# A change to a kernel

A Trainium2 kernel in Tile for eight cores. Each change is traced through the code before it is run; then its result is given, and at the end why.

## The inputs

From the reference program:

~~~python
kernel_name = 'mk_adj_preln_d4_adj_128_38d3dd'
~~~

The reference program's inputs, by name, type and shape, before any split over the cores:

~~~text
x: bfloat16 [64, 256, 128]
adj: bfloat16 [256, 256]
L0_gnn_b_lin: bfloat16 [256]
L0_gnn_a: bfloat16 [256]
L1_gnn_Wi: bfloat16 [128, 128]
L1_gnn_bi: bfloat16 [128]
L1_gnn_We: bfloat16 [256, 1]
L1_gnn_be: bfloat16 [1]
L1_gnn_Wn: bfloat16 [256, 128]
L1_gnn_bn: bfloat16 [128]
L1_gnn_Wm: bfloat16 [256, 128]
L1_gnn_bm: bfloat16 [128]
L2_gnn_q: bfloat16 [128, 128]
L2_gnn_k: bfloat16 [128, 128]
L2_gnn_v: bfloat16 [128, 128]
L3_gnn_w3_w: bfloat16 [128, 256]
L3_gnn_w3_b: bfloat16 [128]
L3_gnn_u3_w: bfloat16 [128, 128]
L3_gnn_u3_b: bfloat16 [128]
L3_gnn_w4_w: bfloat16 [128, 256]
L3_gnn_w4_b: bfloat16 [128]
L3_gnn_w5_w: bfloat16 [128, 256]
L3_gnn_w5_b: bfloat16 [128]
L3_gnn_u5_w: bfloat16 [128, 128]
L3_gnn_u5_b: bfloat16 [128]
~~~

## The kernel

This version passes the check below.

~~~python
import concourse.bass as bass
from concourse import mybir
ALU = mybir.AluOpType
AF = mybir.ActivationFunctionType
AX = mybir.AxisListType
BF = mybir.dt.bfloat16
F32 = mybir.dt.float32
NB = 8
def input_shard_spec():
    return {"x": (("core_a", "core_b", "hbm"), None, None)}
class K:
    pass
def load_weights(k, ins):
    nc, sb = k.nc, k.const
    k.adj = sb.tile([128, 2, 256], BF, name="adj")
    nc.sync.dma_start(out=k.adj[:], in_=ins["adj"][:, :].rearrange("(t p) m -> p t m", p=128))
    k.xin = sb.tile([128, 16, 128], BF, name="xin")
    xr = ins["x"][:, :, :].rearrange("b (t p) d -> p (b t) d", p=128)
    for q in range(4):
        eng = nc.sync if q % 2 == 0 else nc.scalar
        eng.dma_start(out=k.xin[:, 4 * q : 4 * q + 4, :], in_=xr[:, 4 * q : 4 * q + 4, :])
    def col(name, n):
        t = sb.tile([128, n], BF, name="c_" + name)
        nc.gpsimd.dma_start(out=t[:], in_=ins[name][:].rearrange("(c p) -> p c", p=128))
        return t
    def mat(name, chunks):
        t = sb.tile([128, chunks, ins[name].shape[1]], BF, name="m_" + name)
        nc.sync.dma_start(out=t[:], in_=ins[name][:, :].rearrange("(c p) m -> p c m", p=128))
        return t
    def row(name):
        t = sb.tile([1, 128], BF, name="r_" + name)
        nc.gpsimd.dma_start(out=t[:], in_=ins[name][:].rearrange("(o m) -> o m", o=1))
        return t
    k.blin = col("L0_gnn_b_lin", 2)
    k.a = col("L0_gnn_a", 2)
    k.Wi = mat("L1_gnn_Wi", 1)
    k.We = mat("L1_gnn_We", 2)
    k.Wn = mat("L1_gnn_Wn", 2)
    k.Wm = mat("L1_gnn_Wm", 2)
    k.bi = row("L1_gnn_bi")
    k.bn = row("L1_gnn_bn")
    k.bm = row("L1_gnn_bm")
    k.be = sb.tile([128, 1], BF, name="be")
    nc.gpsimd.dma_start(out=k.be[:], in_=ins["L1_gnn_be"][:].rearrange("(o m) -> o m", o=1).to_broadcast([128, 1]))
    k.q = mat("L2_gnn_q", 1)
    k.k = mat("L2_gnn_k", 1)
    k.v = mat("L2_gnn_v", 1)
    k.w3 = mat("L3_gnn_w3_w", 1)
    k.w4 = mat("L3_gnn_w4_w", 1)
    k.w5 = mat("L3_gnn_w5_w", 1)
    k.u3 = mat("L3_gnn_u3_w", 1)
    k.u5 = mat("L3_gnn_u5_w", 1)
    k.b3 = [col("L3_gnn_" + n, 1) for n in ("w3_b", "u3_b", "w4_b", "w5_b", "u5_b")]
def prep(k):
    nc, sb = k.nc, k.const
    k.ident = sb.tile([128, 128], BF, name="ident")
    nc.gpsimd.memset(k.ident[:], 1.0)
    nc.gpsimd.affine_select(out=k.ident[:], in_=k.ident[:], compare_op=ALU.is_equal, fill=0.0, base=0, pattern=[[-1, 128]], channel_multiplier=1)
    k.id125 = sb.tile([128, 128], BF, name="id125")
    nc.vector.tensor_scalar(k.id125[:], k.ident[:], 1.25, None, op0=ALU.mult)
    k.ones = sb.tile([128, 256], BF, name="ones")
    nc.vector.memset(k.ones[:], 1.0)
    k.mhalf = sb.tile([128, 16], F32, name="mhalf")
    nc.vector.memset(k.mhalf[:], -0.5)
    def transp(src_aps, name):
        n = len(src_aps)
        ps = k.gps([128, n, 128], BF)
        for i, s in enumerate(src_aps):
            nc.tensor.transpose(ps[:, i, :], s, k.ident[:])
        t = sb.tile([128, n, 128], BF, name=name)
        nc.vector.tensor_copy(t[:], ps[:])
        return t
    a = k.adj
    t = transp([a[:, 0, 0:128], a[:, 1, 0:128], a[:, 0, 128:256], a[:, 1, 128:256]], "adjT")
    k.adjT = t[:].rearrange("p (t s) n -> p t (s n)", t=2)
    k.maskT = sb.tile([128, 2, 256], BF, name="maskT")
    mt = sb.tile([128, 2, 256], F32, name="mt")
    nc.vector.tensor_scalar(mt[:], k.adjT, 0.0, 0.0025, op0=ALU.is_equal, op1=ALU.mult)
    nc.vector.scalar_tensor_tensor(k.maskT[:], k.adjT, 0.5, mt[:], op0=ALU.mult, op1=ALU.add)
    k.Z = sb.tile([128, 2, 63], BF, name="Z")
    nc.vector.memset(k.Z[:], 0.0)
    nc.vector.tensor_copy(k.Z[:, :, 31:32], k.a[:].unsqueeze(2))
    k.nblin = sb.tile([128, 2], F32, name="nblin")
    nc.vector.tensor_scalar(k.nblin[:], k.blin[:], -1.0, None, op0=ALU.mult)
    k.qab = sb.tile([128, 2, 128], BF, name="qab")
    nc.vector.tensor_scalar(k.qab[:], k.a[:].unsqueeze(2).to_broadcast([128, 2, 128]), 0.25, None, op0=ALU.mult)
    k.We1 = sb.tile([128, 256], BF, name="We1")
    nc.vector.tensor_copy(k.We1[:], k.We[:, 0, 0:1].to_broadcast([128, 256]))
    k.We2 = sb.tile([128, 128], BF, name="We2")
    nc.vector.tensor_copy(k.We2[:], k.We[:, 1, 0:1].to_broadcast([128, 128]))
    k.beh = sb.tile([128, 1], F32, name="beh")
    nc.vector.tensor_scalar(k.beh[:], k.be[:], 0.5, None, op0=ALU.mult)
    qk = transp([k.q[:, 0, :], k.k[:, 0, :]], "qkT")
    gp = k.gps([128, 128], F32)
    nc.tensor.matmul(gp[:], qk[:, 0, :], qk[:, 1, :], start=True, stop=True)
    k.G = sb.tile([128, 128], BF, name="G")
    nc.vector.tensor_copy(k.G[:], gp[:])
    k.WT = sb.tile([128, 3, 128], BF, name="WT")
    for i, w in enumerate((k.w3, k.w4, k.w5)):
        ps = k.gps([128, 128], F32)
        nc.tensor.matmul(ps[:], w[:, 0, 0:128], k.ident[:], start=True, stop=False)
        nc.tensor.matmul(ps[:], w[:, 0, 128:256], k.ident[:], start=False, stop=True)
        nc.vector.tensor_copy(k.WT[:, i, :], ps[:])
    ut = transp([k.u3[:, 0, :], k.u5[:, 0, :]], "UT")
    k.U3T = ut[:, 0, :]
    k.U5h = sb.tile([128, 128], BF, name="U5h")
    nc.vector.tensor_scalar(k.U5h[:], ut[:, 1, :], 0.5, None, op0=ALU.mult)
    k.bz = sb.tile([128, 3], F32, name="bz")
    b = k.b3
    nc.vector.tensor_tensor(k.bz[:, 0:1], b[0][:], b[1][:], op=ALU.add)
    nc.vector.tensor_tensor(k.bz[:, 1:2], b[2][:], b[1][:], op=ALU.add)
    nc.vector.tensor_tensor(k.bz[:, 2:3], b[3][:], b[4][:], op=ALU.add)
    nc.vector.tensor_scalar(k.bz[:, 0:2], k.bz[:, 0:2], 0.5, None, op0=ALU.mult)
    k.X = [sb.tile([128, 2, 128], F32, name=f"X{b}") for b in range(NB)]
    for b in range(NB):
        nc.vector.tensor_scalar(k.X[b][:], k.xin[:, 2 * b : 2 * b + 2, :], 0.5, None, op0=ALU.add)
def layernorm(k, b, h_out):
    nc, sp = k.nc, k.small
    X = k.X[b]
    st = sp.tile([128, 2, 6], F32, tag="st", name="st")
    mv = sp.tile([128, 2, 2], F32, tag="mv", name="mv")
    for t in range(2):
        nc.vector.bn_stats(st[:, t, :], X[:, t, :])
    for t in range(2):
        nc.vector.bn_aggr(mv[:, t, :], st[:, t, :])
    rs = sp.tile([128, 2], F32, tag="rs", name="rs")
    nc.gpsimd.tensor_scalar(rs[:], mv[:, :, 1], 1e-5, None, op0=ALU.add)
    nc.gpsimd.tensor_tensor(rs[:], rs[:], k.mhalf[:, 0:2], op=ALU.pow)
    nm = sp.tile([128, 2], F32, tag="nm", name="nm")
    nc.vector.scalar_tensor_tensor(nm[:], mv[:, :, 0], -1.0, rs[:], op0=ALU.mult, op1=ALU.mult)
    for t in range(2):
        nc.scalar.activation(h_out[:, t, :], X[:, t, :], AF.Relu, bias=nm[:, t : t + 1], scale=rs[:, t : t + 1])
def to_feat(k, h, tag, cp):
    nc = k.nc
    ps = k.gps([128, 2, 128], BF)
    for t in range(2):
        nc.tensor.transpose(ps[:, t, :], h[:, t, :], k.ident[:])
    o = k.work.tile([128, 256], BF, tag=tag, name=tag)
    cp(o[:], ps[:].rearrange("p t n -> p (t n)"))
    return o
def stage0(k, b):
    nc, wk, sp = k.nc, k.work, k.small
    h = wk.tile([128, 2, 128], BF, tag="h0", name="h0")
    layernorm(k, b, h)
    hT = to_feat(k, h, "h0T", nc.vector.tensor_copy)
    W1T, W2T = k.adjT[:, 0, :], k.adjT[:, 1, :]
    v = wk.tile([128, 2, 256], BF, tag="v", name="v")
    nu = wk.tile([128, 2, 256, 2], BF, tag="nu", name="nu")
    for c in range(2):
        ps = k.gps([128, 2, 256], F32)
        nc.tensor.matmul(ps[:, 0, :], W1T[:, c * 128 : c * 128 + 128], hT[:], start=True, stop=True)
        nc.tensor.matmul(ps[:, 1, :], W2T[:, c * 128 : c * 128 + 128], hT[:], start=True, stop=True)
        nc.vector.tensor_copy(v[:, c, :], ps[:, 1, :])
        nc.scalar.activation(
            nu[:, c, :, :].rearrange("p (r k) d -> p r k d", k=8),
            ps[:, 0, :].rearrange("p (k r) -> p r k", k=8).unsqueeze(3).to_broadcast([128, 32, 8, 2]),
            AF.Identity, bias=k.nblin[:, c : c + 1], scale=-1.0)
    E = k.eps.tile([128, 2, 256], F32, tag="E", name="E")
    Ef = E[:].rearrange("p t j -> p (t j)")
    nc.tensor.matmul(Ef, k.id125[:], k.adj[:].rearrange("p t j -> p (t j)"), start=True, stop=True)
    for c in range(2):
        nc.tensor.matmul(Ef, k.qab[:, c, :], v[:, c, :].unsqueeze(1).to_broadcast([128, 2, 256]), start=False, stop=True, skip_group_check=True)
    R = 2
    for c in range(2):
        for r0 in range(0, 32, R):
            M = k.mpool.tile([128, R * 8, 256], BF, tag="M", name="M")
            nc.vector.tensor_tensor(
                M[:].rearrange("p i (j d) -> p i j d", d=2),
                v[:, c, :].rearrange("p (j d) -> p j d", d=2).unsqueeze(1).to_broadcast([128, R * 8, 128, 2]),
                nu[:, c, r0 * 8 : r0 * 8 + R * 8, :].unsqueeze(2).to_broadcast([128, R * 8, 128, 2]),
                op=ALU.max)
            Mv = M[:].rearrange("p (r t g) j -> p r g t j", t=2, g=4)
            for r in range(r0, r0 + R):
                for g in range(4):
                    nc.tensor.matmul(
                        E[32 * g : 32 * g + 32, :, :], k.Z[:, c, 31 - r : 63 - r], Mv[:, r - r0, g, :, :],
                        start=False, stop=True, tile_position=(0, 32 * g), skip_group_check=True)
    mx = sp.tile([128, 2], F32, tag="mx", name="mx")
    nc.vector.reduce_max(mx[:], E[:], axis=AX.X)
    nc.vector.tensor_scalar(mx[:], mx[:], -0.8, None, op0=ALU.mult)
    P = wk.tile([128, 2, 256], BF, tag="P", name="P")
    sm = sp.tile([128, 2], F32, tag="sm", name="sm")
    for t in range(2):
        nc.scalar.activation(P[:, t, :], E[:, t, :], AF.Exp, bias=mx[:, t : t + 1], scale=0.8, accum_out=sm[:, t : t + 1])
    nc.vector.reciprocal(sm[:], sm[:])
    nc.vector.tensor_scalar(sm[:], sm[:], 0.5, None, op0=ALU.mult)
    pp = k.gps([128, 2, 256], BF)
    for tj in range(2):
        for ti in range(2):
            nc.tensor.transpose(pp[:, tj, ti * 128 : ti * 128 + 128], P[:, ti, tj * 128 : tj * 128 + 128], k.ident[:])
    PT = wk.tile([128, 2, 256], BF, tag="PT", name="PT")
    nc.vector.tensor_copy(PT[:], pp[:])
    O = k.gps([128, 2, 128], F32)
    for ti in range(2):
        for tj in range(2):
            nc.tensor.matmul(O[:, ti, :], PT[:, tj, ti * 128 : ti * 128 + 128], h[:, tj, :], start=(tj == 0), stop=(tj == 1))
    T = wk.tile([128, 2, 128], F32, tag="T0", name="T0")
    for t in range(2):
        nc.scalar.activation(T[:, t, :], O[:, t, :], AF.Tanh, scale=sm[:, t : t + 1])
    nc.vector.scalar_tensor_tensor(k.X[b][:], T[:], 0.5, k.X[b][:], op0=ALU.mult, op1=ALU.add)
def elu(k, out, z):
    nc, wk = k.nc, k.work
    m = wk.tile([128, 256], F32, tag="elm", name="elm")
    nc.vector.tensor_scalar(m[:], z, 0.0, None, op0=ALU.min)
    nc.scalar.activation(m[:], m[:], AF.Exp)
    nc.vector.scalar_tensor_tensor(out, m[:], -1.0, z, op0=ALU.add, op1=ALU.max)
def stage1(k, b):
    nc, wk = k.nc, k.work
    h = wk.tile([128, 2, 128], BF, tag="h1", name="h1")
    layernorm(k, b, h)
    hT = to_feat(k, h, "h1T", nc.vector.tensor_copy)
    z = k.gps([128, 256], F32)
    nc.tensor.matmul(z[:], k.bi[:], k.ones[0:1, :], start=True, stop=False)
    nc.tensor.matmul(z[:], k.Wi[:, 0, :], hT[:], start=False, stop=True)
    xhT = wk.tile([128, 256], BF, tag="xhT", name="xhT")
    elu(k, xhT[:], z[:])
    ps = k.gps([128, 2, 128], BF)
    for t in range(2):
        nc.tensor.transpose(ps[:, t, :], xhT[:, t * 128 : t * 128 + 128], k.ident[:])
    xh = wk.tile([128, 2, 128], BF, tag="xh", name="xh")
    nc.vector.tensor_copy(xh[:], ps[:])
    S = k.gps([128, 2, 256], F32)
    for t in range(2):
        nc.tensor.matmul(S[:, t, :], k.We2[:], xhT[:], start=True, stop=False)
        nc.tensor.matmul(S[:, t, :], xhT[:, t * 128 : t * 128 + 128], k.We1[:], start=False, stop=True)
    tt = wk.tile([128, 2, 256], F32, tag="tt", name="tt")
    nc.scalar.activation(tt[:], S[:], AF.Tanh, bias=k.beh[:], scale=0.5)
    eT = wk.tile([128, 2, 256], BF, tag="eT", name="eT")
    nc.vector.scalar_tensor_tensor(eT[:], tt[:], 1.0, k.maskT[:], op0=ALU.add, op1=ALU.mult)
    ag = k.gps([128, 2, 256], F32)
    for t in range(2):
        nc.tensor.matmul(ag[:, 0, :], xh[:, t, :], eT[:, t, :], start=(t == 0), stop=(t == 1))
    for t in range(2):
        nc.tensor.matmul(ag[:, 1, :], k.ones[:, 0:128], eT[:, t, :], start=(t == 0), stop=(t == 1))
    agT = wk.tile([128, 256], BF, tag="agT", name="agT")
    nc.scalar.activation(agT[:], ag[:, 0, :], AF.Copy)
    spT = wk.tile([128, 256], BF, tag="spT", name="spT")
    nc.vector.tensor_tensor(spT[:], ag[:, 1, :], xhT[:], op=ALU.mult)
    z2 = k.gps([128, 256], F32)
    nc.tensor.matmul(z2[:], k.bn[:], k.ones[0:1, :], start=True, stop=False)
    nc.tensor.matmul(z2[:], k.Wn[:, 0, :], agT[:], start=False, stop=False)
    nc.tensor.matmul(z2[:], k.Wn[:, 1, :], spT[:], start=False, stop=True)
    rT = wk.tile([128, 256], BF, tag="rT", name="rT")
    elu(k, rT[:], z2[:])
    y = k.gps([128, 2, 128], F32)
    for t in range(2):
        s = slice(t * 128, t * 128 + 128)
        nc.tensor.matmul(y[:, t, :], k.ones[0:1, 0:128], k.bm[:], start=True, stop=False)
        nc.tensor.matmul(y[:, t, :], xhT[:, s], k.Wm[:, 1, :], start=False, stop=False)
        nc.tensor.matmul(y[:, t, :], rT[:, s], k.Wm[:, 0, :], start=False, stop=True)
    nc.vector.tensor_tensor(k.X[b][:], y[:], k.X[b][:], op=ALU.add)
def stage2(k, b):
    nc, wk, sp = k.nc, k.work, k.small
    h = wk.tile([128, 2, 128], BF, tag="h2", name="h2")
    layernorm(k, b, h)
    hT = to_feat(k, h, "h2T", nc.vector.tensor_copy)
    g = k.gps([128, 256], F32)
    nc.tensor.matmul(g[:], k.G[:], hT[:], start=True, stop=True)
    hv = k.gps([128, 2, 128], F32)
    for t in range(2):
        nc.tensor.matmul(hv[:, t, :], hT[:, t * 128 : t * 128 + 128], k.v[:, 0, :], start=True, stop=True)
    gT = wk.tile([128, 256], BF, tag="gT", name="gT")
    nc.vector.tensor_copy(gT[:], g[:])
    hvs = wk.tile([128, 2, 129], BF, tag="hvs", name="hvs")
    nc.vector.memset(hvs[:, :, 128:129], 1.0)
    nc.scalar.activation(hvs[:, :, 0:128], hv[:], AF.Copy)
    S = k.gps([128, 2, 256], F32)
    for t in range(2):
        nc.tensor.matmul(S[:, t, :], hT[:, t * 128 : t * 128 + 128], gT[:], start=True, stop=True)
    tt = wk.tile([128, 2, 256], F32, tag="tt2", name="tt2")
    nc.scalar.activation(tt[:], S[:], AF.Tanh, scale=1.0 / (8.0 * 128.0 ** 0.5))
    ex = wk.tile([128, 2, 256], BF, tag="ex", name="ex")
    nc.scalar.activation(ex[:], tt[:], AF.Exp, scale=8.0)
    at = wk.tile([128, 2, 256], BF, tag="at", name="at")
    nc.vector.tensor_tensor(at[:], ex[:], k.adjT, op=ALU.mult)
    y = k.gps([128, 2, 129], F32)
    for ti in range(2):
        for tj in range(2):
            nc.tensor.matmul(y[:, ti, :], at[:, tj, ti * 128 : ti * 128 + 128], hvs[:, tj, :], start=(tj == 0), stop=(tj == 1))
    rc = sp.tile([128, 2], F32, tag="rc", name="rc")
    nc.vector.reciprocal(rc[:], y[:, :, 128])
    for t in range(2):
        nc.vector.scalar_tensor_tensor(k.X[b][:, t, :], y[:, t, 0:128], rc[:, t : t + 1], k.X[b][:, t, :], op0=ALU.mult, op1=ALU.add)
def stage3(k, p):
    nc, wk = k.nc, k.work
    h = k.st3.tile([128, 4, 128], BF, tag="h3", name="h3")
    hT = k.st3.tile([128, 512], BF, tag="h3T", name="h3T")
    for i in range(2):
        layernorm(k, 2 * p + i, h[:, 2 * i : 2 * i + 2, :])
    ps = k.gps([128, 4, 128], BF)
    for t in range(4):
        nc.tensor.transpose(ps[:, t, :], h[:, t, :], k.ident[:])
    nc.vector.tensor_copy(hT[:], ps[:].rearrange("p t n -> p (t n)"))
    for step in range(5):
        mps = k.gps([128, 2, 256], F32)
        for i in range(2):
            for t in range(2):
                nc.tensor.matmul(mps[:, i, :], h[:, 2 * i + t, :], k.adjT[:, t, :], start=(t == 0), stop=(t == 1))
        mT = wk.tile([128, 512], BF, tag="mT", name="mT")
        nc.scalar.activation(mT[:], mps[:].rearrange("p i n -> p (i n)"), AF.Copy)
        tz = []
        for w in (1, 0):
            zp = k.gps([128, 512], F32)
            nc.tensor.matmul(zp[:], k.U3T, hT[:], start=True, stop=False)
            nc.tensor.matmul(zp[:], k.WT[:, w, :], mT[:], start=False, stop=True)
            t_ = wk.tile([128, 512], BF, tag=f"tz{w}", name=f"tz{w}")
            nc.scalar.activation(t_[:], zp[:], AF.Tanh, bias=k.bz[:, w : w + 1], scale=0.5)
            tz.append(t_)
        tr, tzz = tz
        q = wk.tile([128, 512], BF, tag="q", name="q")
        nc.vector.tensor_tensor(q[:], tr[:], hT[:], op=ALU.mult)
        hp = k.gps([128, 512], F32)
        nc.tensor.matmul(hp[:], k.WT[:, 2, :], mT[:], start=True, stop=False)
        nc.tensor.matmul(hp[:], k.U5h[:], hT[:], start=False, stop=False)
        nc.tensor.matmul(hp[:], k.U5h[:], q[:], start=False, stop=True)
        hv = wk.tile([128, 512], BF, tag="hv", name="hv")
        nc.scalar.activation(hv[:], hp[:], AF.Tanh, bias=k.bz[:, 2:3])
        nc.vector.tensor_scalar(tzz[:], tzz[:], 0.5, 0.5, op0=ALU.mult, op1=ALU.add)
        nc.vector.tensor_tensor(hv[:], hv[:], hT[:], op=ALU.subtract)
        nc.vector.tensor_tensor(hv[:], tzz[:], hv[:], op=ALU.mult)
        hT2 = k.st3.tile([128, 512], BF, tag="h3T", name="h3T")
        nc.vector.tensor_tensor(hT2[:], hT[:], hv[:], op=ALU.add)
        hT = hT2
        ps = k.gps([128, 4, 128], BF)
        for t in range(4):
            nc.tensor.transpose(ps[:, t, :], hT[:, t * 128 : t * 128 + 128], k.ident[:])
        if step < 4:
            h = k.st3.tile([128, 4, 128], BF, tag="h3", name="h3")
            nc.vector.tensor_copy(h[:], ps[:])
    y = k.const.tile([128, 512], BF, name=f"y{p}")
    for i in range(2):
        nc.vector.tensor_tensor(y[:].rearrange("p (t d) -> p t d", d=128)[:, 2 * i : 2 * i + 2, :], ps[:, 2 * i : 2 * i + 2, :], k.X[2 * p + i][:], op=ALU.add)
    return y
def gather(k, p, y, out):
    nc, tc = k.nc, k.tc
    ev = k.const.tile([128, 8, 512], BF, name=f"ev{p}")
    with tc.collective(replica_groups=[list(range(8))], shared_outs=[ev[:]], sems=1) as cc:
        (recv,) = cc.sems
        inc = cc.remote_dma_broadcast_einops(ev[:], y[:], remote_sem=recv, repeat="R p f -> S p R f")
        cc.wait_inc(recv, inc, acquire=[ev[:]])
    ov = out[:, :, :].rearrange("(r q i) (t p) d -> q p r (i t) d", r=8, q=4, i=2, p=128)
    for r in range(8):
        eng = nc.sync if r % 2 == 0 else nc.scalar
        eng.dma_start(out=ov[p][:, r, :, :], in_=ev[:, r, :].rearrange("p (a d) -> p a d", d=128))
def kernel(tc, ins, outs):
    k = K()
    k.tc, k.nc = tc, tc.nc
    with (
        tc.tile_pool(name="const", bufs=1) as k.const,
        tc.tile_pool(name="work", bufs=2) as k.work,
        tc.tile_pool(name="st3", bufs=5) as k.st3,
        tc.tile_pool(name="small", bufs=6) as k.small,
        tc.tile_pool(name="mp", bufs=4) as k.mpool,
        tc.psum_pool(name="eps", bufs=2) as k.eps,
        tc.psum_pool(name="gps", bufs=6) as gpool,
    ):
        k.gps = lambda shape, dt: gpool.tile(shape, dt, tag="g", name="g")
        load_weights(k, ins)
        prep(k)
        for b in range(NB):
            stage0(k, b)
        for b in range(NB):
            stage1(k, b)
        for b in range(NB):
            stage2(k, b)
        for p in range(4):
            y = stage3(k, p)
            gather(k, p, y, outs[0])
~~~

## The check

Each version is built for the chip and then run in the instruction-level simulator with its race detector on. The run must end, and the outputs must be finite and agree with the reference within bounds. A version can fail by a data race, a semaphore race, a deadlock, NaN or inf, wrong values, a read of memory that it has not written, or a refusal by the build. The simulator fills memory that was never written with NaN and refuses most reads of bytes that still belong to an earlier tile. Tile gives a tile its slot at its first write; tiles of one tag take their slots in the order in which the code first writes them, while other ready work may be reordered; a deadlock over slots is found when the kernel is built.

## Change 1, to the kernel above

~~~diff
--- before.py
+++ after.py
@@ -6,6 +6,9 @@
 BF = mybir.dt.bfloat16
 F32 = mybir.dt.float32
 NB = 8
+FALLBACK_OVER = 128
+N_ACT = 11
+N_POOL = [3, 3, 3, 3, 3, 3, 3, 3]
 def input_shard_spec():
     return {"x": (("core_a", "core_b", "hbm"), None, None)}
 class K:
@@ -35,7 +38,7 @@
     k.a = col("L0_gnn_a", 2)
     k.Wi = mat("L1_gnn_Wi", 1)
     k.We = mat("L1_gnn_We", 2)
-    k.Wn = mat("L1_gnn_Wn", 2)
+    k.Wnn = mat("L1_gnn_Wn", 2)
     k.Wm = mat("L1_gnn_Wm", 2)
     k.bi = row("L1_gnn_bi")
     k.bn = row("L1_gnn_bn")
@@ -51,7 +54,16 @@
     k.u3 = mat("L3_gnn_u3_w", 1)
     k.u5 = mat("L3_gnn_u5_w", 1)
     k.b3 = [col("L3_gnn_" + n, 1) for n in ("w3_b", "u3_b", "w4_b", "w5_b", "u5_b")]
-def prep(k):
+def transp(k, src_aps, name):
+    nc = k.nc
+    n = len(src_aps)
+    ps = k.gps([128, n, 128], BF)
+    for i, s in enumerate(src_aps):
+        nc.tensor.transpose(ps[:, i, :], s, k.ident[:])
+    t = k.const.tile([128, n, 128], BF, name=name)
+    nc.vector.tensor_copy(t[:], ps[:])
+    return t
+def prep0(k):
     nc, sb = k.nc, k.const
     k.ident = sb.tile([128, 128], BF, name="ident")
     nc.gpsimd.memset(k.ident[:], 1.0)
@@ -62,35 +74,44 @@
     nc.vector.memset(k.ones[:], 1.0)
     k.mhalf = sb.tile([128, 16], F32, name="mhalf")
     nc.vector.memset(k.mhalf[:], -0.5)
-    def transp(src_aps, name):
-        n = len(src_aps)
-        ps = k.gps([128, n, 128], BF)
-        for i, s in enumerate(src_aps):
-            nc.tensor.transpose(ps[:, i, :], s, k.ident[:])
-        t = sb.tile([128, n, 128], BF, name=name)
-        nc.vector.tensor_copy(t[:], ps[:])
-        return t
     a = k.adj
-    t = transp([a[:, 0, 0:128], a[:, 1, 0:128], a[:, 0, 128:256], a[:, 1, 128:256]], "adjT")
+    t = transp(k, [a[:, 0, 0:128], a[:, 1, 0:128], a[:, 0, 128:256], a[:, 1, 128:256]], "adjT")
     k.adjT = t[:].rearrange("p (t s) n -> p t (s n)", t=2)
+    k.Wp = sb.tile([128, 2, 256], BF, name="Wp")
+    nc.vector.tensor_scalar(k.Wp[:], k.adjT, 0.0, None, op0=ALU.max)
+    k.Wn = sb.tile([128, 2, 256], BF, name="Wn_")
+    nc.vector.tensor_scalar(k.Wn[:], k.adjT, 0.0, -1.0, op0=ALU.min, op1=ALU.mult)
+    k.D = sb.tile([128, 128], BF, name="D")
+    nc.vector.tensor_copy(k.D[:], k.ident[:])
+    nc.vector.tensor_tensor(k.D[:, 1:128], k.ident[:, 1:128], k.ident[:, 0:127], op=ALU.subtract)
+    k.tri = sb.tile([128, 128], BF, name="tri")
+    nc.gpsimd.memset(k.tri[:], 1.0)
+    nc.gpsimd.affine_select(out=k.tri[:], in_=k.tri[:], compare_op=ALU.is_gt, fill=0.0, base=0, pattern=[[1, 128]], channel_multiplier=-1)
+    k.iota = sb.tile([128, 256], F32, name="iota")
+    nc.gpsimd.iota(k.iota[:], pattern=[[1, 256]], base=0, channel_multiplier=0, allow_small_or_imprecise_dtypes=True)
+    k.eidx = sb.tile([128, 2], F32, name="eidx")
+    nc.gpsimd.iota(k.eidx[:], pattern=[[128, 2]], base=0, channel_multiplier=1, allow_small_or_imprecise_dtypes=True)
+    k.Z = sb.tile([128, 2, 63], BF, name="Z")
+    nc.vector.memset(k.Z[:], 0.0)
+    k.ab = sb.tile([128, 2, 2], BF, name="ab")
+    nc.vector.tensor_copy(k.ab[:, :, 0], k.a[:])
+    nc.vector.tensor_copy(k.ab[:, :, 1], k.blin[:])
+    k.qa = sb.tile([128, 2], BF, name="qa")
+    nc.vector.tensor_scalar(k.qa[:], k.a[:], 0.25, None, op0=ALU.mult)
+    k.X = [sb.tile([128, 2, 128], F32, name=f"X{b}") for b in range(NB)]
+def prep1(k):
+    nc, sb = k.nc, k.const
     k.maskT = sb.tile([128, 2, 256], BF, name="maskT")
     mt = sb.tile([128, 2, 256], F32, name="mt")
     nc.vector.tensor_scalar(mt[:], k.adjT, 0.0, 0.0025, op0=ALU.is_equal, op1=ALU.mult)
     nc.vector.scalar_tensor_tensor(k.maskT[:], k.adjT, 0.5, mt[:], op0=ALU.mult, op1=ALU.add)
-    k.Z = sb.tile([128, 2, 63], BF, name="Z")
-    nc.vector.memset(k.Z[:], 0.0)
-    nc.vector.tensor_copy(k.Z[:, :, 31:32], k.a[:].unsqueeze(2))
-    k.nblin = sb.tile([128, 2], F32, name="nblin")
-    nc.vector.tensor_scalar(k.nblin[:], k.blin[:], -1.0, None, op0=ALU.mult)
-    k.qab = sb.tile([128, 2, 128], BF, name="qab")
-    nc.vector.tensor_scalar(k.qab[:], k.a[:].unsqueeze(2).to_broadcast([128, 2, 128]), 0.25, None, op0=ALU.mult)
     k.We1 = sb.tile([128, 256], BF, name="We1")
     nc.vector.tensor_copy(k.We1[:], k.We[:, 0, 0:1].to_broadcast([128, 256]))
     k.We2 = sb.tile([128, 128], BF, name="We2")
     nc.vector.tensor_copy(k.We2[:], k.We[:, 1, 0:1].to_broadcast([128, 128]))
     k.beh = sb.tile([128, 1], F32, name="beh")
     nc.vector.tensor_scalar(k.beh[:], k.be[:], 0.5, None, op0=ALU.mult)
-    qk = transp([k.q[:, 0, :], k.k[:, 0, :]], "qkT")
+    qk = transp(k, [k.q[:, 0, :], k.k[:, 0, :]], "qkT")
     gp = k.gps([128, 128], F32)
     nc.tensor.matmul(gp[:], qk[:, 0, :], qk[:, 1, :], start=True, stop=True)
     k.G = sb.tile([128, 128], BF, name="G")
@@ -101,7 +122,7 @@
         nc.tensor.matmul(ps[:], w[:, 0, 0:128], k.ident[:], start=True, stop=False)
         nc.tensor.matmul(ps[:], w[:, 0, 128:256], k.ident[:], start=False, stop=True)
         nc.vector.tensor_copy(k.WT[:, i, :], ps[:])
-    ut = transp([k.u3[:, 0, :], k.u5[:, 0, :]], "UT")
+    ut = transp(k, [k.u3[:, 0, :], k.u5[:, 0, :]], "UT")
     k.U3T = ut[:, 0, :]
     k.U5h = sb.tile([128, 128], BF, name="U5h")
     nc.vector.tensor_scalar(k.U5h[:], ut[:, 1, :], 0.5, None, op0=ALU.mult)
@@ -111,9 +132,8 @@
     nc.vector.tensor_tensor(k.bz[:, 1:2], b[2][:], b[1][:], op=ALU.add)
     nc.vector.tensor_tensor(k.bz[:, 2:3], b[3][:], b[4][:], op=ALU.add)
     nc.vector.tensor_scalar(k.bz[:, 0:2], k.bz[:, 0:2], 0.5, None, op0=ALU.mult)
-    k.X = [sb.tile([128, 2, 128], F32, name=f"X{b}") for b in range(NB)]
     for b in range(NB):
-        nc.vector.tensor_scalar(k.X[b][:], k.xin[:, 2 * b : 2 * b + 2, :], 0.5, None, op0=ALU.add)
+        nc.gpsimd.tensor_scalar(k.X[b][:], k.xin[:, 2 * b : 2 * b + 2, :], 0.5, None, op0=ALU.add)
 def layernorm(k, b, h_out):
     nc, sp = k.nc, k.small
     X = k.X[b]
@@ -138,43 +158,205 @@
     o = k.work.tile([128, 256], BF, tag=tag, name=tag)
     cp(o[:], ps[:].rearrange("p t n -> p (t n)"))
     return o
-def stage0(k, b):
-    nc, wk, sp = k.nc, k.work, k.small
-    h = wk.tile([128, 2, 128], BF, tag="h0", name="h0")
-    layernorm(k, b, h)
-    hT = to_feat(k, h, "h0T", nc.vector.tensor_copy)
-    W1T, W2T = k.adjT[:, 0, :], k.adjT[:, 1, :]
-    v = wk.tile([128, 2, 256], BF, tag="v", name="v")
-    nu = wk.tile([128, 2, 256, 2], BF, tag="nu", name="nu")
+def prologue(k):
+    nc, sp, sb = k.nc, k.small, k.const
+    k.h0 = sb.tile([128, 16, 128], BF, name="h0")
+    k.h0T = sb.tile([128, 16 * 128], BF, name="h0T")
+    st = sb.tile([128, 16, 6], F32, name="st0")
+    mv = sb.tile([128, 16, 2], F32, name="mv0")
+    rs = sb.tile([128, 16], F32, name="rs0")
+    nm = sb.tile([128, 16], F32, name="nm0")
+    for q in range(4):
+        s = slice(4 * q, 4 * q + 4)
+        for t in range(4 * q, 4 * q + 4):
+            nc.vector.bn_stats(st[:, t, :], k.xin[:, t, :])
+        for t in range(4 * q, 4 * q + 4):
+            nc.vector.bn_aggr(mv[:, t, :], st[:, t, :])
+        nc.gpsimd.tensor_scalar(rs[:, s], mv[:, s, 1], 1e-5, None, op0=ALU.add)
+        nc.gpsimd.tensor_tensor(rs[:, s], rs[:, s], k.mhalf[:, s], op=ALU.pow)
+        nc.vector.scalar_tensor_tensor(nm[:, s], mv[:, s, 0], -1.0, rs[:, s], op0=ALU.mult, op1=ALU.mult)
+        ps = k.gps([128, 4, 128], BF)
+        for t in range(4 * q, 4 * q + 4):
+            nc.scalar.activation(k.h0[:, t, :], k.xin[:, t, :], AF.Relu, bias=nm[:, t : t + 1], scale=rs[:, t : t + 1])
+            nc.tensor.transpose(ps[:, t - 4 * q, :], k.h0[:, t, :], k.ident[:])
+        nc.vector.tensor_copy(k.h0T[:, 512 * q : 512 * q + 512], ps[:].rearrange("p t n -> p (t n)"))
+    hT = k.h0T
+    g1 = sb.tile([128, 2, 512], BF, name="g1")
+    g4 = sb.tile([128, 512], BF, name="g4")
+    for i in range(2):
+        nc.vector.tensor_tensor(g1[:, i, :], hT[:, 1024 * i : 1024 * i + 512], hT[:, 1024 * i + 512 : 1024 * i + 1024], op=ALU.max)
+    nc.vector.tensor_tensor(g4[:], g1[:, 0, :], g1[:, 1, :], op=ALU.max)
+    hm = sb.tile([128, 1], BF, name="hm")
+    nc.vector.reduce_max(hm[:], g4[:], axis=AX.X)
+    mx = sp.tile([128, 4], F32, name="mx4")
+    for w in range(2):
+        for c in range(2):
+            ps = k.gps([128, 512], F32)
+            nc.tensor.matmul(ps[:], k.Wp[:, w, c * 128 : c * 128 + 128], g4[:], start=True, stop=True)
+            nc.vector.reduce_max(mx[:, 2 * w + c : 2 * w + c + 1], ps[:], axis=AX.X)
+    dn = k.gps([128, 2, 2], F32)
     for c in range(2):
-        ps = k.gps([128, 2, 256], F32)
-        nc.tensor.matmul(ps[:, 0, :], W1T[:, c * 128 : c * 128 + 128], hT[:], start=True, stop=True)
-        nc.tensor.matmul(ps[:, 1, :], W2T[:, c * 128 : c * 128 + 128], hT[:], start=True, stop=True)
-        nc.vector.tensor_copy(v[:, c, :], ps[:, 1, :])
-        nc.scalar.activation(
-            nu[:, c, :, :].rearrange("p (r k) d -> p r k d", k=8),
-            ps[:, 0, :].rearrange("p (k r) -> p r k", k=8).unsqueeze(3).to_broadcast([128, 32, 8, 2]),
-            AF.Identity, bias=k.nblin[:, c : c + 1], scale=-1.0)
+        s = slice(c * 128, c * 128 + 128)
+        nc.tensor.matmul(dn[:, c, 0:1], k.Wn[:, 0, s], hm[:], start=True, stop=False)
+        nc.tensor.matmul(dn[:, c, 0:1], k.Wn[:, 1, s], hm[:], start=False, stop=True)
+        nc.tensor.matmul(dn[:, c, 1:2], k.Wn[:, 1, s], hm[:], start=True, stop=False)
+        nc.tensor.matmul(dn[:, c, 1:2], k.Wp[:, 1, s], hm[:], start=False, stop=True)
+    V = nc.vector
+    f2 = lambda n: sb.tile([128, 2], F32, name=n)
+    up, lo, a2, amb, pos, q2, s2 = (f2(n) for n in ("s_up", "s_lo", "s_a2", "s_amb", "s_pos", "s_q2", "s_s2"))
+    V.scalar_tensor_tensor(lo[:], dn[:, :, 0], -1.01, k.blin[:], op0=ALU.mult, op1=ALU.add)
+    V.tensor_scalar(a2[:], lo[:], 1e-3, None, op0=ALU.is_lt)
+    V.tensor_scalar(amb[:], dn[:, :, 1], 0.0, None, op0=ALU.is_gt)
+    V.tensor_tensor(a2[:], a2[:], amb[:], op=ALU.mult)
+    V.tensor_scalar(s2[:], lo[:], 1e-3, None, op0=ALU.is_ge)
+    V.tensor_tensor(up[:], mx[:, 0:2], mx[:, 2:4], op=ALU.add)
+    V.scalar_tensor_tensor(up[:], up[:], 1.01, k.blin[:], op0=ALU.mult, op1=ALU.add)
+    V.scalar_tensor_tensor(amb[:], up[:], -1e-3, a2[:], op0=ALU.is_gt, op1=ALU.mult)
+    ambb = sb.tile([128, 2], BF, name="ambb")
+    V.tensor_copy(ambb[:], amb[:])
+    pk = k.gps([128, 4], F32)
+    nc.tensor.matmul(pk[:, 0:1], k.tri[:], ambb[:, 0:1], start=True, stop=True)
+    nc.tensor.matmul(pk[:, 1:2], k.tri[:], ambb[:, 1:2], start=True, stop=False)
+    nc.tensor.matmul(pk[:, 1:2], k.ones[:, 0:128], ambb[:, 0:1], start=False, stop=True)
+    nc.tensor.matmul(pk[:, 2:3], k.ones[:, 0:128], ambb[:, 0:1], start=True, stop=False)
+    nc.tensor.matmul(pk[:, 2:3], k.ones[:, 0:128], ambb[:, 1:2], start=False, stop=True)
+    pks = sb.tile([128, 3], F32, name="pks")
+    V.tensor_copy(pks[:], pk[:, 0:3])
+    k.Ki = sb.tile([1, 1], mybir.dt.int32, name="Ki")
+    V.tensor_copy(k.Ki[:], pks[0:1, 2:3])
+    V.scalar_tensor_tensor(q2[:], k.eidx[:], pks[:, 2:3], pks[:, 0:2], op0=ALU.add, op1=ALU.subtract)
+    V.tensor_tensor(pos[:], pks[:, 0:2], q2[:], op=ALU.subtract)
+    V.tensor_tensor(pos[:], pos[:], amb[:], op=ALU.mult)
+    V.tensor_tensor(pos[:], pos[:], q2[:], op=ALU.add)
+    P = sb.tile([128, 2, 256], BF, name="Pm")
+    for c in range(2):
+        V.tensor_scalar(P[:, c, :], k.iota[:], pos[:, c : c + 1], None, op0=ALU.is_equal)
+    k.WA = sb.tile([128, 2, 256], BF, name="WA")
+    wp = k.gps([128, 2, 256], F32)
+    for w in range(2):
+        for c in range(2):
+            nc.tensor.matmul(wp[:, w, :], k.adj[:, c, w * 128 : w * 128 + 128], P[:, c, :], start=(c == 0), stop=(c == 1))
+    V.tensor_copy(k.WA[:], wp[:])
+    pc = k.gps([128, 2, 2], F32)
+    for o in range(2):
+        for c in range(2):
+            nc.tensor.matmul(pc[:, o, :], P[:, c, o * 128 : o * 128 + 128], k.ab[:, c, :], start=(c == 0), stop=(c == 1))
+    pr = k.gps([1, 256], F32)
+    for c in range(2):
+        nc.tensor.matmul(pr[:], k.blin[:, c : c + 1], P[:, c, :], start=(c == 0), stop=(c == 1))
+    V.tensor_copy(k.Z[:, :, 31:32], pc[:, :, 0:1])
+    k.nbA = f2("nbA")
+    V.tensor_scalar(k.nbA[:], pc[:, :, 1], -1.0, None, op0=ALU.mult)
+    k.brow = sb.tile([1, 256], BF, name="brow")
+    nc.scalar.activation(k.brow[:], pr[:], AF.Copy)
+    V.tensor_scalar(q2[:], pos[:], 127.5, None, op0=ALU.is_ge)
+    V.tensor_tensor(q2[:], q2[:], s2[:], op=ALU.mult)
+    V.tensor_scalar(a2[:, 0:1], pks[:, 2:3], 128.5, None, op0=ALU.is_lt)
+    c2 = sb.tile([128, 2], BF, name="c2")
+    V.scalar_tensor_tensor(c2[:], q2[:], a2[:, 0:1], k.a[:], op0=ALU.mult, op1=ALU.mult)
+    gp = k.gps([128, 1], F32)
+    for c in range(2):
+        nc.tensor.matmul(gp[:], k.adj[:, c, 128:256], k.qa[:, c : c + 1], start=(c == 0), stop=False)
+    for c in range(2):
+        nc.tensor.matmul(gp[:], k.adj[:, c, 128:256], c2[:, c : c + 1], start=False, stop=(c == 1))
+    k.gB = sb.tile([128, 2, 128], BF, name="gB")
+    V.tensor_copy(k.gB[:, 0, :], gp[:].to_broadcast([128, 128]))
+    V.tensor_tensor(k.gB[:, 1, :], gp[:].to_broadcast([128, 128]), k.gB[:, 0, :], op=ALU.subtract)
+def lanes(k, b, o, tag):
+    nc, wk = k.nc, k.work
+    hT = k.h0T[:, 256 * b : 256 * b + 256]
+    v = wk.tile([128, 256], BF, tag="v" + tag, name="v")
+    nu = wk.tile([128, 256, 2], BF, tag="nu" + tag, name="nu")
+    ps = k.gps([128, 2, 256], F32)
+    for w in range(2):
+        nc.tensor.matmul(ps[:, w, :], k.WA[:, w, o * 128 : o * 128 + 128], hT, start=True, stop=True)
+    nc.vector.tensor_copy(v[:], ps[:, 1, :])
+    nc.scalar.activation(
+        nu[:].rearrange("p (r k) d -> p r k d", k=8),
+        ps[:, 0, :].rearrange("p (k r) -> p r k", k=8).unsqueeze(3).to_broadcast([128, 32, 8, 2]),
+        AF.Identity, bias=k.nbA[:, o : o + 1], scale=-1.0)
+    return v, nu
+def maxblock(eng, M, v, nu, r0, R):
+    eng.tensor_tensor(
+        M[:].rearrange("p i (j d) -> p i j d", d=2),
+        v[:].rearrange("p (j d) -> p j d", d=2).unsqueeze(1).to_broadcast([128, R * 8, 128, 2]),
+        nu[:, r0 * 8 : r0 * 8 + R * 8, :].unsqueeze(2).to_broadcast([128, R * 8, 128, 2]),
+        op=ALU.max)
+def contract(k, E, M, o, r0, R, first=False):
+    Mv = M[:].rearrange("p (r t g) j -> p r g t j", t=2, g=4)
+    for r in range(r0, r0 + R):
+        for g in range(4):
+            k.nc.tensor.matmul(
+                E[32 * g : 32 * g + 32, :, :], k.Z[:, o, 31 - r : 63 - r], Mv[:, r - r0, g, :, :],
+                start=(first and r == r0), stop=True, tile_position=(0, 32 * g), skip_group_check=not (first and r == r0))
+def overflow(k):
+    nc, tc = k.nc, k.tc
+    k.LB = k.const.tile([128, NB, 512], BF, name="LB")
+    nc.gpsimd.memset(k.LB[:], 0.0)
+    kv = nc.values_load(k.Ki[0:1, 0:1], min_val=0, max_val=256)
+    with tc.If(kv > FALLBACK_OVER):
+        for b in range(NB):
+            v, nu = lanes(k, b, 1, "f")
+            E = k.gps([128, 2, 256], F32)
+            for r0 in range(0, 32, 2):
+                M = k.mpool.tile([128, 16, 256], BF, tag="MP", name="MF")
+                maxblock(nc.vector, M, v, nu, r0, 2)
+                contract(k, E, M, 1, r0, 2, first=(r0 == 0))
+            nc.vector.tensor_copy(k.LB[:, b, :], E[:].rearrange("p t j -> p (t j)"))
+def l0_setup(k, b):
+    nc, wk = k.nc, k.work
+    s = K()
+    s.v, s.nu = lanes(k, b, 0, "a")
+    hT = k.h0T[:, 256 * b : 256 * b + 256]
+    ps = k.gps([128, 2, 128], F32)
+    for t in range(2):
+        nc.tensor.matmul(ps[:, t, :], hT[:, t * 128 : t * 128 + 128], k.WA[:, 0, 0:128], start=True, stop=False)
+        nc.tensor.matmul(ps[:, t, :], k.ones[0:1, 0:128], k.brow[:, 0:128], start=False, stop=True)
+    s.uT = wk.tile([128, 2, 128], BF, tag="uT", name="uT")
+    nc.vector.tensor_copy(s.uT[:], ps[:])
+    return s
+def l0_pairs(k, b, s):
+    nc = k.nc
+    hT2 = k.h0T[:, 256 * b : 256 * b + 256].unsqueeze(1).to_broadcast([128, 2, 256])
     E = k.eps.tile([128, 2, 256], F32, tag="E", name="E")
+    s.E = E
     Ef = E[:].rearrange("p t j -> p (t j)")
     nc.tensor.matmul(Ef, k.id125[:], k.adj[:].rearrange("p t j -> p (t j)"), start=True, stop=True)
-    for c in range(2):
-        nc.tensor.matmul(Ef, k.qab[:, c, :], v[:, c, :].unsqueeze(1).to_broadcast([128, 2, 256]), start=False, stop=True, skip_group_check=True)
-    R = 2
-    for c in range(2):
-        for r0 in range(0, 32, R):
-            M = k.mpool.tile([128, R * 8, 256], BF, tag="M", name="M")
-            nc.vector.tensor_tensor(
-                M[:].rearrange("p i (j d) -> p i j d", d=2),
-                v[:, c, :].rearrange("p (j d) -> p j d", d=2).unsqueeze(1).to_broadcast([128, R * 8, 128, 2]),
-                nu[:, c, r0 * 8 : r0 * 8 + R * 8, :].unsqueeze(2).to_broadcast([128, R * 8, 128, 2]),
-                op=ALU.max)
-            Mv = M[:].rearrange("p (r t g) j -> p r g t j", t=2, g=4)
-            for r in range(r0, r0 + R):
-                for g in range(4):
+    nc.tensor.matmul(Ef, k.ident[:], k.LB[:, b, :], start=False, stop=True, skip_group_check=True)
+    for i in range(2):
+        nc.tensor.matmul(E[:], k.gB[:, i, :], hT2, start=False, stop=True, skip_group_check=True)
+    na, npl, RD = N_ACT, N_POOL[b], 4
+    AFT = []
+    if na:
+        for t in range(2):
+            A = k.afp.tile([128, 4, 256], F32, tag=f"A{t}", name="A")
+            for q in range(2):
+                nc.tensor.matmul(A[:, 2 * q : 2 * q + 2, :], k.WA[:, 1, 0:128], hT2, start=True, stop=True)
+            AFT.append(A)
+    D4, I4 = (x[:].rearrange("p (k r) -> p k r", r=32) for x in (k.D, k.ident))
+    ra = 32 - na
+    rp = ra - npl
+    jobs = [(i / max(na, 1), "A", ra + i, 1) for i in range(na)]
+    jobs += [(i / max(npl, 1), "P", rp + i, 1) for i in range(npl)]
+    nd = (rp + RD - 1) // RD
+    jobs += [(i / nd, "D", i * RD, min(RD, rp - i * RD)) for i in range(nd)]
+    for _, kind, r, R in sorted(jobs):
+        if kind == "A":
+            M = k.mpool.tile([128, 8, 256], BF, tag="MA", name="MA")
+            for t in range(2):
+                tab = I4 if r == ra else D4
+                for q in range(2):
                     nc.tensor.matmul(
-                        E[32 * g : 32 * g + 32, :, :], k.Z[:, c, 31 - r : 63 - r], Mv[:, r - r0, g, :, :],
-                        start=False, stop=True, tile_position=(0, 32 * g), skip_group_check=True)
+                        AFT[t][:, 2 * q : 2 * q + 2, :], s.uT[:, t, :], tab[:, 2 * q : 2 * q + 2, r : r + 1].to_broadcast([128, 2, 256]),
+                        start=False, stop=True, skip_group_check=True)
+                nc.scalar.activation(M[:, 4 * t : 4 * t + 4, :], AFT[t][:], AF.Relu)
+        else:
+            M = k.mpool.tile([128, 8 * R, 256], BF, tag="M" + kind + str(R), name="M" + kind)
+            maxblock(nc.vector if kind == "D" else nc.gpsimd, M, s.v, s.nu, r, R)
+        contract(k, E, M, 0, r, R)
+def l0_softmax(k, b, s):
+    nc, wk, sp = k.nc, k.work, k.small
+    E, h = s.E, k.h0[:, 2 * b : 2 * b + 2, :]
     mx = sp.tile([128, 2], F32, tag="mx", name="mx")
     nc.vector.reduce_max(mx[:], E[:], axis=AX.X)
     nc.vector.tensor_scalar(mx[:], mx[:], -0.8, None, op0=ALU.mult)
@@ -238,8 +420,8 @@
     nc.vector.tensor_tensor(spT[:], ag[:, 1, :], xhT[:], op=ALU.mult)
     z2 = k.gps([128, 256], F32)
     nc.tensor.matmul(z2[:], k.bn[:], k.ones[0:1, :], start=True, stop=False)
-    nc.tensor.matmul(z2[:], k.Wn[:, 0, :], agT[:], start=False, stop=False)
-    nc.tensor.matmul(z2[:], k.Wn[:, 1, :], spT[:], start=False, stop=True)
+    nc.tensor.matmul(z2[:], k.Wnn[:, 0, :], agT[:], start=False, stop=False)
+    nc.tensor.matmul(z2[:], k.Wnn[:, 1, :], spT[:], start=False, stop=True)
     rT = wk.tile([128, 256], BF, tag="rT", name="rT")
     elu(k, rT[:], z2[:])
     y = k.gps([128, 2, 128], F32)
@@ -350,19 +532,33 @@
         tc.tile_pool(name="work", bufs=2) as k.work,
         tc.tile_pool(name="st3", bufs=5) as k.st3,
         tc.tile_pool(name="small", bufs=6) as k.small,
-        tc.tile_pool(name="mp", bufs=4) as k.mpool,
-        tc.psum_pool(name="eps", bufs=2) as k.eps,
-        tc.psum_pool(name="gps", bufs=6) as gpool,
     ):
-        k.gps = lambda shape, dt: gpool.tile(shape, dt, tag="g", name="g")
         load_weights(k, ins)
-        prep(k)
-        for b in range(NB):
-            stage0(k, b)
-        for b in range(NB):
-            stage1(k, b)
-        for b in range(NB):
-            stage2(k, b)
-        for p in range(4):
-            y = stage3(k, p)
-            gather(k, p, y, outs[0])
+        with tc.tile_pool(name="mp", bufs=3) as k.mpool:
+            with tc.psum_pool(name="gps0", bufs=8) as gp:
+                k.gps = lambda shape, dt: gp.tile(shape, dt, tag="g", name="g")
+                prep0(k)
+                prologue(k)
+                overflow(k)
+                prep1(k)
+            with (
+                tc.psum_pool(name="eps", bufs=2, reuse_waits="tile") as k.eps,
+                tc.psum_pool(name="afp", bufs=1, reuse_waits="tile") as k.afp,
+                tc.psum_pool(name="gps1", bufs=2, reuse_waits="tile") as gp1,
+            ):
+                k.gps = lambda shape, dt: gp1.tile(shape, dt, tag="g", name="g")
+                s = l0_setup(k, 0)
+                for b in range(NB):
+                    sn = l0_setup(k, b + 1) if b + 1 < NB else None
+                    l0_pairs(k, b, s)
+                    l0_softmax(k, b, s)
+                    s = sn
+        with tc.psum_pool(name="gps2", bufs=8, reuse_waits="tile") as gp2:
+            k.gps = lambda shape, dt: gp2.tile(shape, dt, tag="g", name="g")
+            for b in range(NB):
+                stage1(k, b)
+            for b in range(NB):
+                stage2(k, b)
+            for p in range(4):
+                y = stage3(k, p)
+                gather(k, p, y, outs[0])
~~~

### Trace

1. The diff in order.
- Constants `FALLBACK_OVER`, `N_ACT = 11`, `N_POOL` of 3.
- `k.Wn` from the weights becomes `k.Wnn`; `transp` moves to module level.
- `prep` splits: `prep0` adds Wp, Wn, D, tri, iota, eidx, ab, qa; `prep1` keeps the rest and writes X on GpSimd.
- `prologue`: layernorm of all 16 tiles, bounds, a feature permutation, WA, Z, nbA, brow, gB.
- `lanes`, `maxblock`, `contract`; `overflow` with a runtime `If` that fills LB.
- `l0_setup`, `l0_pairs`, `l0_softmax` replace `stage0`; new PSUM tags A0, A1 and mp tags MP, MA, MP1, MD4, MD2.
- `stage1` reads `Wnn`; pools are scoped, PSUM in three phases.

2. Names. `k.Wn` now holds the negative part of adjT. The only old readers are the two z2 lines, and both now read `k.Wnn`. `nblin` and `qab` disappear together with `stage0`. `k.Z` is zeroed in `prep0`, and column 31 is written by `V.tensor_copy(k.Z[:, :, 31:32], pc[:, :, 0:1])` before any `contract`. X is written in `prep1`, before the first `l0_softmax` adds to it. `l0_softmax` defines `h` and `E` for the kept tail. Nothing is left unwritten.

3. PSUM banks. gps0 is 8 one-bank slots. In the second phase E is 2 KiB in 2 slots, `A` is `[128, 4, 256]` F32 = 4 KiB = 2 banks for each of two tags, and gps1 has 2: 2+4+2 = 8. gps2 is 8. Each phase fits exactly.

4. Accumulation groups. The Trainium skill's PSUM page says a starting matmul clears the bits of its bank on the quadrants it writes, not the data. Does dn, with four groups in one bank, lose sums? Each column's pair ends before the next start, so finished data stays. pk, pc, wp and uT's `ps` have the same sequential form. E starts over all partitions with `Ef` and every later matmul adds. In the fallback, `start=(first and r == r0)` holds once for each g at r=0, and each clears its own 32-partition quadrant; r=1 to 31 add. Both halves of A start with separate banks, q=0 and q=1.

5. Permutation. tri keeps 1 where m-p > 0, so pk column 0 is an exclusive prefix; column 1 adds the total of chunk 0; column 2 is K. A marked feature gets its prefix, another K + e - prefix. For chunk 0 with marks at e=0 and e=2: pos(0)=0, pos(2)=1, pos(1)=K+1-1=K. This is a permutation, and `P` has one 1 per row. `eidx` is p+128c as needed.

6. Is skipping features right? Since h is non-negative, lo = b - 1.01·(negative parts)·hm bounds u+v+b from below, and up bounds it from above using g4, the elementwise maximum. Sure-positive features give max = v, and c2 adds their a when pos ≥ 128 and K ≤ 128. Sure-negative ones give -u-b, constant over j, which softmax cancels. `dn[:, :, 1]` = 0 means v is zero, also constant. With K > 128, c2 is 0 and LB holds all upper 128 lanes. gB carries 0.25·W2a plus this, split into a bf16 head and remainder, and hT2 supplies columns j. The arithmetic closes.

7. ACT rows. na=11, npl=3, ra=21, rp=18. At r=21 `I4` adds u of row 32k+21; at r=22 `D4` adds u(32k+22)-u(32k+21), leaving u(32k+22); the last is r=31. The sorted keys keep A jobs in ascending r. Relu(u+v+b) differs from max(v,-u-b) by u+b, constant over j for that row, and a row uses one kind throughout. M index 4t+k matches `(r t g)`. D jobs are r0=0,4,8,12 with R=4 and 16 with R=2; P takes 18 to 20. All 32 rows are covered once.

8. Ordering on A. Each Relu reads both banks before the next adding matmul. Tile tracks these accesses, so PE and ACT are serialized. GpSimd's `maxblock` operands are v, nu and M, all SBUF. `V.tensor_tensor(k.gB[:, 1, :], ...)` has one PSUM input, legal for VectorE.

9. Slots and deadlock. va, nua, uT have 2 slots; `l0_setup(b+1)` runs while b is live, giving two generations. At b+2 generation b has finished its pairs in code order. gps1 tiles are evacuated before a third is needed: pp goes to PT, O to T0. A(b) waits for the last Relu of b-1, which depends on nothing later. In the fallback vf, nuf and MP recycle within the block. No cycle appears.

10. The runtime branch. Ki is an int32 copy of K, read by `values_load` within 0 to 256. LB is zeroed before the `If`, so both paths leave it written. Tile's dependency tracking covers LB for the later identity matmul.

11. SBUF space. mp: MP 8, MA 4, MP1 4, MD4 16, MD2 8 KiB, three each = 120 KiB. Const is about 91,200 bytes, of which y and ev are 36,864 and are first written after mp closes. Work is about 51,300, of which about 38,000 are tags of stages 1 to 3; st3 is 10,240 and small about 1,700. If every tag held space throughout, the sum is about 277,000 bytes, above the roughly 208 KiB usable. Tile, however, gives a slot at the first write: during layer 0 the live part is about 277,300 - 36,900 - 38,000 - 10,200 = 192,200 bytes, under about 208 KiB. After mp closes the whole is about 154,400. The printed scoping of mp fits this second reading, but the builder's reservation of a pool is not in the lines.

12. Remaining legality. `reduce_max` into bf16 `hm` is a maximum, not a sum, so no low-precision accumulation arises. Layernorm on xin rather than xin+0.5 is shift invariant. The `reuse_waits="tile"` argument belongs to the builder; no printed line contradicts it.

13. Weighing: data flow, groups, slots and arithmetic close. The riskiest new access is the adding matmul into A after ACT reads it, closed by Tile's tracking in step 8. The remaining doubt is a refusal over SBUF, which first-write allocation answers. The forecast is a pass.

Verdict before the run: it passes the check (chance of passing: 68 in 100).

### Result

The version was refused by the build.

~~~text
AssertionError: tensor_tensor on nc.gpsimd: max with in0 dt.bfloat16, in1 dt.bfloat16 and out dt.bfloat16 has no Pool-engine datapath: with a floating-point out the Pool engine runs only pow, or add, subtract and mult on floating-point inputs (neuron-cc: NCC_IBIR766 "the Pool engine only supports pow/add/subtract/mult for float TensorTensor", or NCC_IXCG966 / NCC_IXCG083 when in0 is a 32- or 64-bit integer); use nc.vector.tensor_tensor
~~~

## Trying a fix

The message refuses a `tensor_tensor` on GpSimd whose op is max with both inputs and the output bf16: with a floating-point output that engine runs only pow, add, subtract and mult. `maxblock` issues `op=ALU.max` on bf16 `v`, `nu` and `M`. The fallback passes `nc.vector`, but `l0_pairs` picks `nc.vector if kind == "D" else nc.gpsimd`, and `N_POOL` makes three "P" jobs in every batch, rows 18 to 20. Step 8 checked only that these operands lie in SBUF, not the op. The repair can give the max to an engine that has it. Passing `nc.vector` there changes no value and leaves the row split, the ScalarE rows and all tiles as they are; a GpSimd subtract would need a further rectifying pass. The other printed GpSimd `tensor_tensor` calls use pow, which is allowed.

~~~diff
--- before.py
+++ after.py
@@ -353,5 +353,5 @@
         else:
             M = k.mpool.tile([128, 8 * R, 256], BF, tag="M" + kind + str(R), name="M" + kind)
-            maxblock(nc.vector if kind == "D" else nc.gpsimd, M, s.v, s.nu, r, R)
+            maxblock(nc.vector, M, s.v, s.nu, r, R)
         contract(k, E, M, 0, r, R)
 def l0_softmax(k, b, s):
~~~

Both `maxblock` calls now run on VectorE, which already ran this max over the same shapes, so the refusal goes. Rows 18 to 20 keep their one-row tiles and values, and no slot or PSUM bank is added. What the refusal may have hidden remains: the SBUF total with 120 KiB of max tiles, which depends on allocation at the first write, the runtime branch, and the numerics of the feature permutation. The data flow closes on paper, so a pass is more likely than not. Chance of passing: 77 in 100.

The patched version was refused by the build.

~~~text
ValueError: Not enough space for pool "mp" with 120 kb per partition, max_allocated=0 in MemoryType.SB. There was 57.0625 kb per partition left
Pool allocated at kernel.py:537
~~~

### A second try, on top of the first

The run shows that the first fault is gone and that a second, which it hid, now shows. Pool "mp" needs 120 KiB per partition and 57.0625 are left. Its five tags are MP 8, MA 4, MP1 4, MD4 16 and MD2 8 KiB, 40 in all, times `bufs=3`. The builder reserves the outer pools whole, `y` and `ev` included: 208 less 57.0625 is 150.94 KiB, close to the 154,400 bytes of step 11, whose first-write reading was wrong. The change's MD4 tiles and third buffer set it off. With the outer pools as they are, the repair has to bring mp to 57 KiB or less. With `RD` at 2, MD4 vanishes and the 24 KiB left take 48 at `bufs=2`. At `bufs=3` they would take 72, and two buffers with MD4 kept would take 80, so both lines are needed.

~~~diff
--- before.py
+++ after.py
@@ -326,5 +326,5 @@
     for i in range(2):
         nc.tensor.matmul(E[:], k.gB[:, i, :], hT2, start=False, stop=True, skip_group_check=True)
-    na, npl, RD = N_ACT, N_POOL[b], 4
+    na, npl, RD = N_ACT, N_POOL[b], 2
     AFT = []
     if na:
@@ -535,5 +535,5 @@
     ):
         load_weights(k, ins)
-        with tc.tile_pool(name="mp", bufs=3) as k.mpool:
+        with tc.tile_pool(name="mp", bufs=2) as k.mpool:
             with tc.psum_pool(name="gps0", bufs=8) as gp:
                 k.gps = lambda shape, dt: gp.tile(shape, dt, tag="g", name="g")
~~~

48 KiB fit in the 57.0625 left, about 9 KiB spare. `rp` is 18, so nine two-row jobs cover rows 0 to 17 once; 18 to 20 and 21 to 31 stay as they were. Each M tile is released by its own contraction, so two slots per tag close no cycle. PSUM stays at eight banks in each phase. The runtime branch, slot reuse in it and the permutation's numerics have not yet run and carry the remaining risk. Chance of passing: 77 in 100.

The patched version passed the check.

The patched version passed; it was not run on a chip. The patch cures both refusals and gives up GpSimd's share of the max, `bufs=3` and the four-row tiles. Its last two lines were tested only together. Opening a pool for `y` and `ev` after mp closes would free their 36 KiB, which with the 57.0625 left is still short of 120 KiB. "third buffer" is wrong: the change lowered `bufs` from 4 to 3, and what grew is the sum of the tags, from 8 to 40 KiB. "over the same shapes" is wrong: VectorE had not run this max on `[128, 8, 256]` tiles.

## Why change 1 failed

The first rule comes from the build's message: a Pool `tensor_tensor` with a floating-point output has no max. Before the change every such max was issued on `nc.vector`, and the Pool `tensor_tensor` in `layernorm` used pow.

The second rule is borne out by the next refusal: a pool needs the sum of its tags, each at its largest tile, times `bufs`, and that must fit beside the pools open around it at their full size, with tiles that are first written only later counted in. Before the change "mp" held a single 8 KiB tag in 4 buffers, 32 KiB in all, so more buffers did no harm while there was one small tag.

On a chip. The build refuses this version, so no program exists and nothing reaches a chip.

The trace in hindsight. Step 8 stopped short with a sentence that is true but not enough: "GpSimd's `maxblock` operands are v, nu and M, all SBUF." It left the operation and the dtype untested. Step 12, headed remaining legality, did not return to it, and step 7 even listed "P takes 18 to 20". The printed code showed `ALU.max` in a `tensor_tensor` only on VectorE and `ALU.pow` on Pool; that new pairing called for a check. The GPSIMD page of the Trainium skill puts "Elementwise add/mul/max on a tile" on VectorE, but as a matter of speed, so the message is what states the rule.

Step 11 had the deciding sum, about 277,000 bytes if every tag held space throughout, and set it aside for a count of live tiles. The second run contradicts that reading: giving a slot at the first write does not shrink what a pool reserves. The scoping of mp frees its space for what is opened after it closes, not for `y` and `ev` in the const pool, which is open around it.

Step 13 was then false twice: space was not the only remaining doubt about a refusal, and first-write allocation did not answer it. The patched version passed with the PSUM groups, the permutation and the slots as traced in steps 3 to 9, apart from the three changed lines. The result does not show whether the branch in `overflow` was taken.

To carry over. When a change moves a vector `tensor_tensor` to `nc.gpsimd`, check the ALU operation and the dtypes against what Pool runs, not only whether the operands lie in SBUF: a floating-point max is refused there. For SBUF space, add up every tag times `bufs` over all pools that are open together, not only the tiles that are live.
